# A change to a kernel

A Trainium2 kernel in raw Bass. Each change is traced through the code before it is run; then its result is given, and at the end why.

## The inputs

From the reference program:

~~~python
kernel_name = 'mk_prb_d1_jaxref_r8_21e11b'
~~~

The reference program's inputs, by name, type and shape:

~~~text
L0_attn_x: float32 [8, 512, 128]
L0_attn_Wq: float32 [128, 128]
L0_attn_Wk: float32 [128, 128]
L0_attn_Wv: float32 [128, 128]
L0_attn_Wb: float32 [16, 128]
L0_attn_bb: float32 [16]
L0_attn_Wo: float32 [128, 128]
L0_attn_bo: float32 [128]
L0_attn_scale: float32 [128]
L0_ffn_g1: float32 [128]
L0_ffn_g2: float32 [128]
L0_ffn_wq: float32 [128, 1024]
L0_ffn_wk: float32 [128, 256]
L0_ffn_wv: float32 [128, 256]
L0_ffn_wo: float32 [1024, 128]
L0_ffn_router_w: float32 [128, 8]
L0_ffn_router_b: float32 [8]
L0_ffn_w1: float32 [8, 128, 256]
L0_ffn_w2: float32 [8, 128, 256]
L0_ffn_w3: float32 [8, 256, 128]
~~~

## The kernel

This version passes the check below. Parts that the changes do not touch are left out, as marked.

~~~python
import concourse.bass as bass
from concourse import mybir
from contextlib import ExitStack
F32 = mybir.dt.float32
F32R = mybir.dt.float32r
I32 = mybir.dt.int32
BF16 = mybir.dt.bfloat16
U32 = mybir.dt.uint32
ALU = mybir.AluOpType
ACT = mybir.ActivationFunctionType
AX = mybir.AxisListType
B, T, D = 8, 512, 128
P = 128
NT = T // P
LH, LD = 16, 8
HQ, HKV, HD = 16, 4, 64
G = HQ // HKV
E, HID = 8, 256
CAP = (B * T) // 8
# ... lines 20 to 29 stand in the diff
for _n, _w in CONST:
    COFF[_n] = (_at, _w)
    _at += _w
NCONST = _at
# ... lines 34 to 40 left out
def body_steps():
    side = {n: [] for n in range(HQ)}
    def put(n, at, *steps):
        side[n] += [(at, st) for st in steps]
# ... lines 45 to 47 left out
        later, rel = (n + 1, rel) if n + 1 < HQ else (0, rel - 1)
# ... lines 49 to 76 left out
    put(6, 5, ("P2", -1, 0))
    put(7, 3, ("P3", -1, 0))
# ... lines 79 to 86 stand in the diff
    put(8, 3, ("LM", 1, 0))
    put(9, 1, ("LMR", 1, 0))
# ... lines 89 to 117 left out
    steps = []
# ... lines 119 to 127 left out
        for at, group in enumerate(main):
# ... lines 129 to 146 left out
        self.steps, self.at, self.total = {}, {}, {}
# ... lines 148 to 169 left out
        own = self.at[body].get((name, kind, rel, i))
        if own is not None:
            return self.base(b, body, name) + own
        before = {0: (-1,), 1: (0, 1), B - 1: (1,), B: (B - 1,), -1: ()}[body]
# ... lines 174 to 186 left out
        before = {0: -1, 1: 1, B - 1: 1, B: B - 1}.get(body)
# ... lines 188 to 193 left out
def attention_kernel(nc, x, w_lin, w_lout, w_att, w_out, w_up, w_down, w_router, g1, rows, consts, out):
    ctx = ExitStack()
    with ctx:
        def sb(name, shape, dt=F32):
            return ctx.enter_context(nc.sbuf_tensor(name, shape, dt))
        def sem(name):
            return ctx.enter_context(nc.semaphore(name))
        c_all = sb("c_all", [P, NCONST])
# ... lines 202 to 206 left out
        def const(name):
            a, w = COFF[name]
            return c_all[:, a:a + w]
        def row(name):
            a, w = ROFF[name]
            return rows_sb[:, a:a + w]
# ... lines 213 to 219 left out
        xt = sb("xt", [P, 2, NT, D])
        xn = sb("xn", [P, NT, D])
        xres = sb("xres", [P, NT, D])
        xg = sb("xg", [P, NT, D])
        sq = sb("sq", [P, NT, D])
        st = sb("st", [P, 10, NT])
        xgt = sq[:, :, :].rearrange("p n d -> p (n d)")
# ... lines 227 to 232 left out
        rot = sb("rot", [P, 2, T])
        r_a = sb("r_a", [P, 2, T])
        r_m = sb("r_m", [P, 2, T])
        r_sin = sb("r_sin", [P, 2, T])
        r_swap = sb("r_swap", [P, 2, T])
        row_h = sb("row_h", [P, 2, T], F32R)
        row_l = sb("row_l", [P, 2, T], F32R)
        qk_l = sb("qk_l", [P, 2, T])
# ... lines 241 to 243 left out
        beta_w = sb("beta_w", [P, T])
        vT, z_w, rden_w = r_m[:, 1, :], r_a[:, 0, :], r_a[:, 1, :]
        rden_l = sb("rden_l", [P, NT, LH])
# ... lines 247 to 253 stand in the diff
        qs = sb("qs", [P, NQ, T], F32R)
        v1 = sb("v1", [P, NT * HKV, HD])
        half = sb("half", [P, NT])
        NPT = P * (NT * (NT + 1) // 2)
        NH = 4
# ... lines 259 to 261 left out
        p_area = sb("p_area", [P, NH * NPT])
        prob = p_area[:, :].rearrange("p (a n) -> p a n", a=NH)
        pt = sb("pt", [P, NH, NPT])
# ... lines 265 to 271 stand in the diff
        mi = sb("mi", [P, NT])
        eq = sb("eq", [P, NT, E])
# ... lines 274 to 278 left out
        emi = sb("emi", [P, NT, 2, E])
        tk = sb("tk", [P, 10, NT, 2])
# ... lines 281 to 317 stand in the diff
        s_ed = sem("s_ed")
        s_ea = sem("s_ea")
# ... lines 320 to 345 left out
        s_wr = sem("s_wr")
        s_tr = sem("s_tr")
# ... lines 348 to 355 stand in the diff
        s_top = sem("s_top")
        s_share = sem("s_share")
        s_pick = sem("s_pick")
        s_rk = sem("s_rk")
# ... lines 360 to 375 stand in the diff
        s_ehc = sem("s_ehc")
        s_ehp = sem("s_ehp")
        s_ehg = sem("s_ehg")
        s_eht = sem("s_eht")
# ... lines 380 to 396 stand in the diff
        POFF = [sum(T - P * i for i in range(j)) for j in range(NT)]
        QOFF = [sum(P * (i + 1) for i in range(qt)) for qt in range(NT)]
# ... lines 399 to 402 left out
        def bcast(ap, n):
            return ap.unsqueeze(2).to_broadcast([ap.shape[0], ap.shape[1], n])
        def tile(ap, n):
            return ap[:, n * P:(n + 1) * P]
# ... lines 407 to 419 left out
        def in_rows(b, rel, kind, i, earlier=0):
# ... lines 421 to 432 left out
        def _(sp):
# ... lines 434 to 442 left out
            sp.dma_start(xt[:, 1], xv[1]).then_inc(s_x[1], 16)
            def body(b, which):
                def at(name, kind, rel, i):
                    return order.value(b, which, name, kind, rel, i)
                for kind, rel, i in order.steps[which]:
# ... lines 448 to 452 left out
                    elif kind in ("Q", "K"):
# ... lines 454 to 456 left out
                        for to in range(0, P, HD // 2):
                            of = to ^ (HD // 2)
                            sp.dma_start(r_swap[to:to + HD // 2, r, :], r_sin[of:of + HD // 2, r, :]).then_inc(done, 16)
# ... lines 460 to 468 left out
                    elif kind == "KL":
                        sp.wait_ge(s_low, at("low", kind, rel, i))
                        r = turn_of("K", i)
                        done, _ = in_rows(b, rel, "K", i)
                        for a in range(2):
                            for to in (0, HD):
# ... lines 475 to 537 stand in the diff
                own = pool_own[0]
                for kind, rel, i in order.steps[which]:
                    if kind in ("QR", "KR"):
                        when(pool, *own)
                        own = (s_rot, at("rot", kind, rel, i))
                        pool.wait_ge(s_ed, at("ed", kind[0], rel, i))
# ... lines 544 to 549 stand in the diff
                        r, k = before(pair, 1, HQ // 2)
                        when(pool, s_fill, at("fill", "RR", rel + r, k))
                        nc.gpsimd.tensor_copy(rden_q[:, :, a, :],
                                              rden[:, i % NH, :].unsqueeze(2).to_broadcast([P, NT, HD])).then_inc(s_wr, 1)
                    if kind in ("LR", "ZB"):
# ... lines 555 to 562 left out
                        if kind == "LR":
                            dst = wide[:, :, :].rearrange("p n (h d) -> p n h d", h=LH)
                            part = zb[:, 0].unsqueeze(3).to_broadcast([P, NT, LH, LD])
                        else:
                            dst = wide[:, :, :].rearrange("p n (d h) -> p n d h", h=LH)
                            part = rden_l[:, :, :].unsqueeze(2).to_broadcast([P, NT, LD, LH])
                        nc.gpsimd.tensor_copy(dst, part).then_inc(s_wide, 1)
                    if kind == "LK":
                        pool.wait_ge(s_vrep, 16 * (b + 1))
                        pool.wait_ge(s_lphi, at("lphi", "LE", rel, 1))
                        nc.gpsimd.tensor_tensor(seen[:, i, :], seen[:, i, :], kl, ALU.mult).then_inc(s_kv, 1)
                    if kind in ("LO", "ZO"):
                        pool.wait_ge(s_scan, at("scan", {"LO": "LS", "ZO": "ZS"}[kind], rel, i))
                        mine = seen[:, i, :] if kind == "LO" else z_w
                        nc.gpsimd.tensor_tensor(mine, mine, ql, ALU.mult).then_inc(s_seen, 1)
                    if kind in ROOTS:
                        when(pool, *own)
                        own = (s_rstd, at("rstd", kind, rel, i))
                        pool.wait_ge(s_var, at("var", kind, rel, i))
                        a, o = ROOTS[kind]
# ... lines 583 to 603 stand in the diff
            def split_product(out_, lh, ll, rh, rl):
                nc.tensor.matmul(out_, lh, rh, start=True, stop=False)
                nc.tensor.matmul(out_, lh, rl, start=False, stop=False)
                return nc.tensor.matmul(out_, ll, rh, start=False, stop=True)
            def body(b, which):
                ring = order.ring(b, which)
                def at(name, kind, rel, i):
                    return order.value(b, which, name, kind, rel, i)
                for kind, rel, i in order.steps[which]:
# ... lines 613 to 627 left out
                    if kind == "M":
# ... lines 629 to 631 left out
                        if qt == 0:
                            pe.wait_ge(*in_rows(b, rel, "Q", n // 2))
                            pe.wait_ge(*in_rows(b, rel, "K", n // (2 * G)))
# ... lines 635 to 684 left out
                            last = nc.tensor.transpose(tile(bk, n), src[:, n, :], const("ident"))
# ... lines 686 to 711 left out
                            last = nc.tensor.transpose(tile(bk, n), wide[:, n, :], const("ident"))
# ... lines 713 to 732 left out
                    elif kind == "XF":
                        pe.wait_ge(s_xf, at("xf", "H1R", rel, 0))
                        for n in range(NT):
                            last = nc.tensor.transpose(tile(bk, n), xf[:, n, :], const("ident"))
# ... lines 737 to 748 left out
                            last = nc.tensor.matmul(dst, const("ones"), ohc[:, n, :, :].rearrange("p k e -> p (k e)"),
                                                    start=False, stop=True)
                        last.then_inc(s_fill, 1)
                    elif kind == "RK":
                        pe.wait_ge(s_pick, at("pick", "P3", rel, 0))
                        for n in range(NT):
                            dst = bk[:, n * E:(n + 1) * E]
                            nc.tensor.matmul(dst, const("upto"), pick[:, n, :], start=True, stop=False)
# ... lines 757 to 808 stand in the diff
            nc.scalar.activation(watt_h[:, 0:HQ * HD], watt[:, 0:HQ * HD], ACT.Copy, scale=HD ** -0.5)
            nc.scalar.activation(watt_h[:, HQ * HD:], watt[:, HQ * HD:], ACT.Copy)
            nc.scalar.activation(wlin_h[:, :], wlin[:, :], ACT.Copy).then_inc(s_wsplit, 1)
            def body(b, which):
                ring = order.ring(b, which)
                def at(name, kind, rel, i):
                    return order.value(b, which, name, kind, rel, i)
                def empty(dst, src, step):
                    act.wait_ge(s_fill, at("fill", *step))
                    nc.scalar.activation(dst, src, ACT.Copy).then_inc(s_ea, 1)
                for step in order.steps[which]:
# ... lines 820 to 860 left out
                    elif kind == "XH":
                        act.wait_ge(s_ea, at("ea", "XG", rel, 0))
                        nc.scalar.activation(xg_h[:, :], xgt[:, :], ACT.Copy).then_inc(s_hi, 1)
                    elif kind == "LW":
                        act.wait_ge(s_vst, 16 * (b + 1))
                        when(act, s_fill, at("fill", "CN", rel - 1, 0))
                        act.dma_start(lin_area[:, :], v_rows.rearrange("(h e) t -> h (e t)", e=LD)
                                      .unsqueeze(1).to_broadcast([LH, LD, LD * T])).then_inc(s_vrep, 16)
                    elif kind in ("QH", "KH"):
                        act.wait_ge(s_rot, at("rot", kind[0] + "R", rel, i))
# ... lines 871 to 874 left out
                        nc.scalar.activation(row_h[:, r, :], rot[:, r, :], ACT.Copy).then_inc(s_hi, 1)
                    elif kind == "XG":
                        act.wait_ge(s_fill, at("fill", *step))
                        nc.scalar.activation(xgt[:, :], bk[:, :], ACT.Copy, scale=g1_sb[:, :]).then_inc(s_ea, 1)
                    elif kind == "XR":
                        when(act, s_var, at("var", "H1S", -1, 0))
                        act.wait_ge(s_norm, at("norm", "LNR", rel, 0))
                        nc.scalar.activation(xres[:, :, :], xn[:, :, :], ACT.Copy).then_inc(s_res, 1)
# ... lines 883 to 885 left out
                    elif kind == "EE":
                        act.wait_ge(s_elu, at("elu", *step))
                        nc.scalar.activation(r_m[:, i, :], r_m[:, i, :], ACT.Exp).then_inc(s_eluexp, 1)
                    elif kind == "DX":
                        act.wait_ge(s_dif, at("dif", *step))
                        nc.scalar.activation(tk[:, 0, :, 1], tk[:, 0, :, 0], ACT.Exp).then_inc(s_dexp, 1)
            run_bodies(act, body)
# ... lines 893 to 919 stand in the diff
            links = [0]
            def setup(ins):
# ... lines 922 to 926 left out
            chained = [0]
            last_own = [(s_setup, 1)]
            def body(b, which):
                ring = order.ring(b, which)
                def at(name, kind, rel, i):
                    return order.value(b, which, name, kind, rel, i)
                def link(ins):
                    chained[0] += 1
                    ins.then_inc(s_chain, 1)
                    dve.wait_ge(s_chain, chained[0])
# ... lines 937 to 947 left out
                def root(of, rel, i):
                    dve.wait_ge(s_rstd, at("rstd", of, rel, i))
                    return bcast(st[:, ROOTS[of][1], :], D)
                own = last_own[0]
                for step in order.steps[which]:
                    kind, rel, i = step
                    bk = side_bank[ring[step][0]] if step in ring else None
                    if kind == "M":
                        n, qt = i
                        dve.wait_ge(s_sc, at("sc", *step))
                        v.tensor_reduce(negm[:, n % NH, qt:qt + 1], score_bank[scored(b, rel, n, qt)][:, 0:(qt + 1) * P],
                                        AX.X, ALU.max, negate=True).then_inc(s_mx, 1)
                        continue
                    if kind == "D":
                        dve.wait_ge(s_exp, at("exp", "X", rel, (i, NT - 1)))
                        v.reciprocal(rden[:, i % NH, :], den[:, i % NH, :]).then_inc(s_rden, 1)
                        continue
                    if kind == "V":
# ... lines 966 to 969 left out
                        v.tensor_tensor(oT[:, i % 2, :], bk[:, :], rden_t[:, :], ALU.mult).then_inc(s_ed, 1)
                        continue
                    if kind in ("LS", "ZS"):
# ... lines 973 to 976 left out
                        v.tensor_tensor_scan(mine, beta_w[:, :], seen[:, i, :] if kind == "LS" else kl, 0.0,
                                             ALU.mult, ALU.add).then_inc(s_scan, 1)
# ... lines 979 to 985 stand in the diff
                        dve.wait_ge(s_x[(b + rel) % 2], 16 * ((b + rel) // 2 + 1))
                        when(dve, s_res, at("res", "XR", rel - 1, 0))
# ... lines 988 to 994 left out
                    elif kind == "LNR":
                        v.tensor_tensor(xn[:, :, :], xn[:, :, :], root("LN", rel, i), ALU.mult).then_inc(s_norm, 1)
                        own = (s_norm, at("norm", *step))
                    elif kind == "LM":
                        link(v.tensor_tensor(st[:, 1, :], st[:, 3, :], st[:, 3, :], ALU.mult))
                        link(v.scalar_tensor_tensor(st[:, 1, :], st[:, 0, :], 1.0 / D, st[:, 1, :], ALU.mult, ALU.mult))
                        v.tensor_scalar(st[:, 4, :], st[:, 1, :], 1.0, EPS, ALU.mult, ALU.add).then_inc(s_var, 1)
                        own = (s_var, at("var", *step))
                    elif kind == "LMR":
                        if which == -1:
# ... lines 1005 to 1010 left out
                            v.tensor_tensor(wlin_l[:, :], wlin[:, :], wlin_h[:, :], ALU.subtract).then_inc(s_const, 1)
                        v.tensor_tensor(xg[:, :, :], xn[:, :, :], root("LM", rel, i), ALU.mult).then_inc(s_norm, 1)
# ... lines 1013 to 1061 left out
                    elif kind == "CN":
                        filled(step)
                        dve.wait_ge(s_ea, at("ea", "ZR", rel, 0))
                        v.tensor_tensor(atT[:, :], bk[:, :], rden_w, ALU.mult).then_inc(s_ed, 1)
# ... lines 1066 to 1081 left out
                    elif kind == "LYR":
                        v.tensor_tensor(yl[:, :, :], yl[:, :, :], xt[:, (b + rel) % 2], ALU.add).then_inc(s_la, 1)
                        own = (s_la, at("la", *step))
                    elif kind == "H1":
                        dve.wait_ge(s_wo, at("wo", "WO", rel, HQ // 2 - 1))
                        link(v.tensor_tensor(h1[:, :, :], xres[:, :, :],
                                             wo_bank[:, :].rearrange("p (n d) -> p n d", n=NT), ALU.add))
                        own = (s_chain, chained[0])
# ... lines 1090 to 1097 stand in the diff
                        filled(step)
                        r = turn_of(kind, i)
                        turn, name = before(PROJ.index(f"{kind}{i}"), 2, len(PROJ))
# ... lines 1101 to 1106 left out
                    elif kind in ("QL", "KL"):
                        dve.wait_ge(s_hi, at("hi", kind[0] + "H", rel, i))
                        r = turn_of(kind[0], i)
                        v.tensor_tensor(row_l[:, r, :], rot[:, r, :], row_h[:, r, :], ALU.subtract).then_inc(s_low, 1)
# ... lines 1111 to 1115 left out
                    if kind in ("LG", "G2"):
                        less = const("less").unsqueeze(1).to_broadcast([P, NT, E])
                        for k in (0,) if kind == "LG" else (1,):
# ... lines 1119 to 1123 left out
                            if k == 0:
                                v.scalar_tensor_tensor(lg[:, 1], oh[:, :, 0, :], -3.0e38, lg[:, 0], ALU.mult,
                                                       ALU.add).then_inc(s_top, 1)
# ... lines 1127 to 1129 left out
                    elif kind == "G3":
# ... lines 1131 to 1134 left out
                        v.tensor_tensor(carry[:, :, :], ohc[:, NT - 1], oh[:, NT - 1], ALU.add).then_inc(s_oh, 1)
                        v.tensor_tensor(tk[:, 0, :, 0], mx[:, 1, :], mx[:, 0, :], ALU.subtract).then_inc(s_dif, 1)
                        own = (s_dif, at("dif", "DX", rel, 0))
                    if kind == "PC":
# ... lines 1139 to 1141 left out
                        v.tensor_tensor(pos[:, :, 1, :], cnt[:, :, 1, :], pos[:, :, 0, :], ALU.add).then_inc(s_ed, 1)
                        own = (s_ed, at("ed", *step))
                    elif kind == "P2":
# ... lines 1145 to 1149 left out
                        iota = const("iota").unsqueeze(1).to_broadcast([P, NT, E])
# ... lines 1151 to 1156 left out
                    elif kind == "P3":
                        iota = const("iota").unsqueeze(1).to_broadcast([P, NT, E])
                        v.tensor_copy(pickc[:, 0], pcarry[:, :])
                        link(v.tensor_tensor(pick[:, :, :], iota, tk[:, 3, :, 0:1].to_broadcast([P, NT, E]), ALU.is_equal))
# ... lines 1161 to 1167 stand in the diff
                        fit = tk[:, 1]
                        dve.wait_ge(s_dexp, at("dexp", "DX", rel, 0))
                        link(v.tensor_scalar(tk[:, 5, :, 0], tk[:, 0, :, 1], 1.0, None, ALU.add))
# ... lines 1171 to 1174 left out
                        v.tensor_tensor(tk[:, 9, :, 0], tk[:, 7, :, 0], tk[:, 7, :, 1], ALU.add)
                        link(v.tensor_tensor(tk[:, 9, :, 1], tk[:, 8, :, 0], tk[:, 8, :, 1], ALU.add))
                        own = (s_chain, chained[0])
# ... lines 1178 to 1205 stand in the diff
            c3 = cmp[:, 0:E * B * NT].rearrange("p (e k) -> p e k", e=E)
            step(v.tensor_tensor(c3, bcast(total[:, 0], B * NT),
# ... lines 1208 to 1244 stand in the diff
    ang = np.arange(t, dtype=np.float32)[:, None] * inv.astype(np.float32)[None, :]
    ang = np.concatenate([ang, ang], axis=1)
    sign = np.concatenate([-np.ones(width // 2), np.ones(width // 2)]).astype(np.float32)
    cos, sin = np.cos(ang), np.sin(ang) * sign
    return np.tile(cos.T, (P // width, 1)), np.tile(sin.T, (P // width, 1))
def constants():
# ... lines 1251 to 1258 left out
    none = np.zeros((P, LH))
    c["pair_h"] = np.concatenate([c["pick_h"], none, none, c["pick_h"]], axis=1)
    c["iota"] = np.tile(np.arange(E), (P, 1))
# ... lines 1262 to 1267 stand in the diff
    return np.ascontiguousarray(np.concatenate([c[n] for n, _ in CONST], axis=1).astype(np.float32))
def kernel(**inputs):
    import numpy as np
# ... lines 1271 to 1295 left out
~~~

## The check

Each version is built for the chip and then run in the instruction-level simulator with its race detector on. The run must end, and the outputs must be finite and agree with the reference within bounds. A version can fail by a data race, a semaphore race, a deadlock, NaN or inf, wrong values, a read of memory that it has not written, or a refusal by the build. The simulator fills memory that was never written with NaN and refuses most reads of bytes that still belong to an earlier tile. The race detector takes semaphore waits and drains, with what follows from them, as order. Queue order serves between TensorE's matmuls and transposes, except in the row-tile case below; on another engine it does not order a compute instruction's write after an earlier compute instruction's read, whatever the distance. It also counts as data races, when nothing orders them, two engines on one PSUM bank and 32-partition quadrant, reads included; two matmuls from different row tiles of one tiling mode into one bank and quadrant; and two Pool instructions in which different Q7 cores both read or both write the same 16 partitions, the cores being counted from each operand's start partition. A wait on an engine's compute instruction covers its earlier compute instructions. Most reads of SBUF or PSUM bytes last written under another tensor's name are refused, padding included.

## Change 1, to the kernel above

~~~diff
--- before.py
+++ after.py
@@ -20,10 +20,17 @@
 SG = 4
 NS = -(-(B * NT + E - 1) // SG) * SG
 NG = NS // SG
+MOST = 2 * CAP // P
+REGION = [(E - 1) * MOST] + [e * MOST for e in range(E - 1)]
+SPARE = (E - 1) * MOST + B * NT
+NFILL, FILL = 15, 6
+W = 2 * D + 4
+RING = 4
 EPS = 1e-6
 LN_EPS = 1e-5
 CONST = [("ident", P), ("mask_qk", P), ("upto", P), ("ones", P), ("pick_h", LH),
-         ("pair_h", 64), ("iota", E), ("less", E), ("steps", B * NT), ("tiles", NS),
+         ("pair_h", 64), ("iota", E), ("less", E), ("steps", B * NT), ("tiles", NS), ("ids", B * NT),
+         ("region", E),
          ("cos_l", T), ("sin_l", T), ("cos_s", T), ("sin_s", T)]
 COFF = {}
 _at = 0
@@ -79,8 +86,8 @@
     put(7, 7, ("RA", -1, 0))
     put(8, 5, ("RK", -1, 0))
     put(9, 5, ("RB", -1, 0))
-    put(11, 5, ("RC", -1, 0))
     put(12, 3, ("R2", -1, 0))
+    put(13, 1, ("SC", -1, 0))
     put(6, 7, ("LNA", 1, 0))
     put(7, 5, ("LN", 1, 0))
     put(8, 1, ("LNR", 1, 0))
@@ -247,7 +254,7 @@
         h1 = sb("h1", [P, NT, D])
         atT = sb("atT", [P, T])
         yl = sb("yl", [P, NT, D])
-        ob = sb("ob", [P, NT, D])
+        row_out = sb("row_out", [P, NT, W])
         kh = sb("kh", [P, HKV, T], F32R)
         klo = sb("klo", [P, HKV, T], F32R)
         NQ = 8
@@ -265,7 +272,8 @@
         rden_q = sb("rden_q", [P, NT, 2, HD])
         rden_t = sb("rden_t", [P, T])
         oT = sb("oT", [P, 2, T])
-        xf = sb("xf", [P, NT, D])
+        xf, rest = row_out[:, :, 0:D], row_out[:, :, D:2 * D]
+        share, token = row_out[:, :, 2 * D], row_out[:, :, 2 * D + 1]
         xfT = atT
         lg = sb("lg", [P, 2, NT, E])
         mx = sb("mx", [P, 2, NT])
@@ -281,37 +289,29 @@
         pick = sb("pick", [P, NT, E])
         pickc = sb("pickc", [P, NT, E])
         pcarry = sb("pcarry", [P, E])
-        xf_all = p_area[:, 0:B * NT * D].rearrange("p (n d) -> p n d", d=D)
-        pick_all = sb("pick_all", [P, B * NT, E])
-        rank_all = sb("rank_all", [P, B * NT])
-        share_all = sb("share_all", [P, B * NT])
         total = sb("total", [P, 4, E])
-        slot_f = sb("slot_f", [P, B * NT])
-        slot = sb("slot", [P, B * NT], U32)
-        expert_f = sb("expert_f", [P, NS])
+        slot_f = sb("slot_f", [P, NT])
+        slot = sb("slot", [P, NT], U32)
+        expert_f = sb("expert_f", [P, 3, NS])
         expert = sb("expert", [P, NS], I32)
+        source = sb("source", [P, NS], I32)
         stage = p_area[:, :]
         watt, wlin = stage[:, 0:NW], stage[:, NW:NW + 5 * D + LH]
         wup = lin_area[:, :].rearrange("p (e n) -> p e n", e=E)
         wdown = pt[:, :, :].rearrange("p a n -> p (a n)")[:, 0:E * 2 * D].rearrange("p (e c n) -> p e c n", e=E, c=2)
         cmp = oT[:, :, :].rearrange("p a t -> p (a t)")
-        ob_zero = sb("ob_zero", [P, D])
-        xs, ys = xt[:, 0], yl
-        xsT = h1
-        eht = [xgt, atT[:, :]]
-        yg = [xn, xres]
-        ehc, ehp = (rest.rearrange("p a (k n) -> p (a k) n", n=HID) for rest in (r_a[:, :, :], r_m[:, :, :]))
-        ehg = qk_l[:, :, :].rearrange("p a (k n) -> p (a k) n", n=HID)
-        sorted_x = nc.dram_tensor("sorted_x", (NS * P, D), F32).ap()
-        sorted_y = nc.dram_tensor("sorted_y", (NS * P, D), F32).ap()
-        tokens_x = nc.dram_tensor("tokens_x", (B, P, NT * D), F32).ap()
+        empty_row = sb("empty_row", [P, W])
+        xs = [p_area[:, r * SG * W:(r + 1) * SG * W].rearrange("p (k w) -> p k w", w=W) for r in range(RING)]
+        xsT = [xn, xg]
+        ehc, ehp = (part[:, :, :].rearrange("p a (k n) -> p (a k) n", n=HID) for part in (r_a, r_m))
+        ehg = [part[:, :, :].rearrange("p a (k n) -> p (a k) n", n=HID) for part in (qk_l, rot)]
+        eht = [r_sin, r_swap]
+        sorted_rows = nc.dram_tensor("sorted_rows", (NFILL * FILL * P, W), F32).ap()
         v_rows = nc.dram_tensor("v_rows", (P, T), F32).ap()
-        partial = nc.dram_tensor("partial", (B, P, NT * D), F32).ap()
         bank = [ctx.enter_context(nc.psum_tensor(f"bank{i}", [P, 512], F32)) for i in range(8)]
         s_load = sem("s_load")
         s_late = sem("s_late")
         s_x = [sem("s_x0"), sem("s_x1")]
-        s_out = sem("s_out")
         s_wsplit = sem("s_wsplit")
         s_const = sem("s_const")
         s_fill = sem("s_fill")
@@ -348,8 +348,6 @@
         s_p = sem("s_p")
         s_wo = sem("s_wo")
         s_xf = sem("s_xf")
-        s_xfst = sem("s_xfst")
-        s_xfl = sem("s_xfl")
         s_oh = sem("s_oh")
         s_dif = sem("s_dif")
         s_dexp = sem("s_dexp")
@@ -360,16 +358,13 @@
         s_chain = sem("s_chain")
         s_half = sem("s_half")
         s_setup = sem("s_setup")
-        s_pe_end = sem("s_pe_end")
         s_act_end = sem("s_act_end")
-        s_dve_end = sem("s_dve_end")
         s_zero = sem("s_zero")
         s_tot = sem("s_tot")
-        s_slot = sem("s_slot")
         s_expert = sem("s_expert")
         s_scat = sem("s_scat")
         s_wexp = sem("s_wexp")
-        s_xs = sem("s_xs")
+        s_xs = [sem(f"s_xs{r}") for r in range(RING)]
         s_xst = sem("s_xst")
         s_xstc = sem("s_xstc")
         s_eup = sem("s_eup")
@@ -380,17 +375,11 @@
         s_ehtc = sem("s_ehtc")
         s_ey = sem("s_ey")
         s_ys = sem("s_ys")
-        s_yst = sem("s_yst")
-        s_ysfree = sem("s_ysfree")
-        s_yg = [sem("s_yg0"), sem("s_yg1")]
-        s_pin = sem("s_pin")
-        s_fin = sem("s_fin")
-        s_done = sem("s_done")
+        s_done = [sem(f"s_done{r}") for r in range(RING)]
         block = ctx.enter_context(nc.Block())
         xv = x.rearrange("b (n p) d -> b p n d", p=P)
-        sxv = sorted_x.rearrange("(i k p) d -> i p k d", k=SG, p=P)
-        syv = sorted_y.rearrange("(i k p) d -> i p k d", k=SG, p=P)
-        ov = out.rearrange("b (n p) d -> b p n d", p=P)
+        blocks = sorted_rows.rearrange("(t p) w -> t p w", p=P)
+        out_rows = out.rearrange("b t d -> (b t) d")
         NLOAD, NLATE = 5, 3
         order = Order()
         WQ, WK, WV = 0, 1024, 1280
@@ -475,63 +464,37 @@
                                 of = slice(a * HD, (a + 1) * HD)
                                 sp.dma_start(kh[to:to + HD, 2 * i + a, :].bitcast(F32), row_h[of, r, :].bitcast(F32)).then_inc(done, 16)
                                 sp.dma_start(klo[to:to + HD, 2 * i + a, :].bitcast(F32), row_l[of, r, :].bitcast(F32)).then_inc(done, 16)
-                    elif kind == "LG":
-                        sp.wait_ge(s_xf, at("xf", "H1R", rel, 0))
-                        sp.dma_start(tokens_x[b - 1], xf[:, :, :].rearrange("p n d -> p (n d)")).then_inc(s_xfst, 16)
-                    elif kind == "R2":
-                        sp.wait_ge(s_rk, at("rk", "R2", rel, 0))
-                        sp.dma_start(partial[b - 1], ob[:, :, :].rearrange("p n d -> p (n d)")).then_inc(s_out, 16)
                     elif kind == "LYR" and b + 2 < B:
                         sp.wait_ge(s_la, at("la", "LYR", rel, 0))
                         sp.dma_start(xt[:, b % 2], xv[b + 2]).then_inc(s_x[b % 2], 16)
                     elif kind == "LY" and b == B - 1:
                         sp.wait_ge(s_fill, at("fill", "CN", rel, 0))
                         sp.dma_start(wup[:, :, :], w_up).then_inc(s_wexp, 16)
+                    elif kind == "H1" and which == B:
+                        sp.wait_ge(s_wo, at("wo", "WO", rel, HQ // 2 - 1))
+                        sp.dma_start(wdown[:, :, :, :], w_down.rearrange("e (c p) n -> p e c n", p=P)).then_inc(s_wexp, 16)
             run_bodies(sp, body)
-            sp.wait_ge(s_pe_end, 1)
-            sp.wait_ge(s_xfst, 16 * B)
-            sp.dma_start(xf_all[:, :, :].rearrange("p (b n) d -> p b (n d)", b=B),
-                         tokens_x.rearrange("b p m -> p b m")).then_inc(s_xfl, 16)
-            sp.dma_start(wdown[:, :, :, :], w_down.rearrange("e (c p) n -> p e c n", p=P)).then_inc(s_wexp, 16)
-            sp.nop().then_inc(s_ysfree, 1)
             sp.wait_ge(s_scat, 16 * B * NT)
-            sp.dma_start(xs, sxv[0]).then_inc(s_xs, 16)
-            sp.wait_ge(s_xst, 1)
-            sp.dma_start(xs, sxv[1]).then_inc(s_xs, 16)
-            with sp.Fori(1, NG - 1) as i:
-                sp.wait_ge(s_xst, i + 1)
-                sp.dma_start(xs, sxv[i + 1]).then_inc(s_xs, 16)
-                sp.wait_ge(s_ys, i)
-                sp.dma_start(syv[i - 1], ys[:, :, :]).then_inc(s_yst, 16)
-                sp.wait_ge(s_yst, 16 * i)
-                sp.nop().then_inc(s_ysfree, 1)
-            for i in (NG - 1, NG):
-                sp.wait_ge(s_ys, i)
-                sp.dma_start(syv[i - 1], ys[:, :, :]).then_inc(s_yst, 16)
-                if i < NG:
-                    sp.wait_ge(s_yst, 16 * i)
-                    sp.nop().then_inc(s_ysfree, 1)
-            sp.wait_ge(s_out, 16 * B)
-            sp.dma_start(ob[:, :, :].rearrange("p n d -> p (n d)"), partial[0]).then_inc(s_pin, 16)
-            with sp.Fori(1, B) as i:
-                sp.wait_ge(s_fin, i)
-                sp.dma_start(ov[i - 1], ob[:, :, :]).then_inc(s_done, 16)
-                sp.wait_ge(s_done, 16 * i)
-                sp.dma_start(ob[:, :, :].rearrange("p n d -> p (n d)"), partial[i]).then_inc(s_pin, 16)
-            sp.wait_ge(s_fin, B)
-            sp.dma_start(ov[B - 1], ob[:, :, :]).then_inc(s_done, 16)
-            sp.wait_ge(s_done, 16 * B)
+            sp.wait_ge(s_expert, 1)
+            for i in range(NG):
+                if i >= RING:
+                    sp.wait_ge(s_done[i % RING], 16 * SG * (i // RING))
+                for k in range(SG):
+                    at_ = sp.value_load(source[0:1, i * SG + k:i * SG + k + 1], min_val=0, max_val=SPARE)
+                    sp.dma_start(xs[i % RING][:, k, :], blocks[bass.ds(at_, 1)].rearrange("t p w -> p (t w)"))\
+                        .then_inc(s_xs[i % RING], 16)
+            for r in range(RING):
+                sp.wait_ge(s_done[r], 16 * SG * len(range(r, NG, RING)))
         ROOTS = {"LN": (2, 3), "LM": (4, 5), "H1S": (6, 7), "LYS": (8, 9)}
         @block.gpsimd
         def _(pool):
             nc.gpsimd.memset(half[:, :], -0.5).then_inc(s_half, 1)
             pool.wait_ge(s_half, 1)
-            nc.gpsimd.memset(ob_zero[:, :], 0.0).then_inc(s_half, 1)
+            nc.gpsimd.memset(empty_row[:, :], 0.0).then_inc(s_half, 1)
             pool.wait_ge(s_half, 2)
-            for i in range(NS // SG):
-                pool.dma_start(sxv[i].rearrange("p k d -> p k d"),
-                               ob_zero[:, :].unsqueeze(1).to_broadcast([P, SG, D])).then_inc(s_zero, 16)
-            pool_own = [(s_half, 2)]
+            nc.gpsimd.memset(empty_row[:, 2 * D + 1:2 * D + 2].bitcast(U32), B * T).then_inc(s_half, 1)
+            pool.wait_ge(s_half, 3)
+            pool_own = [(s_half, 3)]
             def body(b, which):
                 def at(name, kind, rel, i):
                     return order.value(b, which, name, kind, rel, i)
@@ -544,6 +507,15 @@
                         pool.wait_ge(*swapped(b, rel, kind[0], i))
                         r = turn_of(kind[0], i)
                         nc.gpsimd.tensor_tensor(rot[:, r, :], rot[:, r, :], r_swap[:, r, :], ALU.add).then_inc(s_rot, 1)
+                    if kind == "D" and which == 0 and 1 <= i <= NFILL:
+                        pool.dma_start(blocks[(i - 1) * FILL:i * FILL].rearrange("t p w -> p t w"),
+                                       empty_row[:, :].unsqueeze(1).to_broadcast([P, FILL, W])).then_inc(s_zero, 16)
+                    if kind == "SC":
+                        pool.wait_ge(s_zero, 16 * NFILL)
+                        pool.wait_ge(s_rk, at("rk", "R2", rel, 0))
+                        for n in range(NT):
+                            pool.indirect_dma_start(sorted_rows[:, :], bass.IndirectOffsetOnAxis(ap=slot[:, n:n + 1], axis=0),
+                                                    row_out[:, n, :], None).then_inc(s_scat, 16)
                     if kind == "D":
                         pool.wait_ge(s_rden, at("rden", kind, rel, i))
                         pair, a = i // 2, i % 2
@@ -583,21 +555,13 @@
                         nc.gpsimd.tensor_tensor(st[:, o, :], st[:, a, :], half[:, :], ALU.pow).then_inc(s_rstd, 1)
                 pool_own[0] = own
             run_bodies(pool, body)
-            pool.wait_ge(s_zero, 16 * (NS // SG))
-            pool.wait_ge(s_slot, 1)
-            pool.wait_ge(s_xfl, 16)
-            for t in range(B * NT):
-                pool.indirect_dma_start(sorted_x[:, :], bass.IndirectOffsetOnAxis(ap=slot[:, t:t + 1], axis=0),
-                                        xf_all[:, t, :], None).then_inc(s_scat, 16)
-            pool.wait_ge(s_yst, 16 * (NS // SG))
-            for i in range(B):
-                if i >= 2:
-                    pool.wait_ge(s_fin, i - 1)
-                for n in range(NT):
-                    t = i * NT + n
-                    pool.indirect_dma_start(yg[i % 2][:, n, :], None, sorted_y[:, :],
-                                            bass.IndirectOffsetOnAxis(ap=slot[:, t:t + 1], axis=0))\
-                        .then_inc(s_yg[i % 2], 16)
+            for i in range(NG):
+                for k in range(SG):
+                    pool.wait_ge(s_ys, i * SG + k + 1)
+                    row_ = xs[i % RING]
+                    pool.indirect_dma_start(out_rows, bass.IndirectOffsetOnAxis(
+                        ap=row_[:, k, 2 * D + 1:2 * D + 2].bitcast(U32), axis=0),
+                        row_[:, k, D:2 * D], None, bounds_check=B * T - 1, oob_is_err=False).then_inc(s_done[i % RING], 16)
         @block.tensor
         def _(pe):
             pe.wait_ge(s_load, 16 * NLOAD)
@@ -757,52 +721,64 @@
                             last = nc.tensor.matmul(dst, const("ones"), pickc[:, n, :], start=False, stop=True)
                         last.then_inc(s_fill, 1)
             run_bodies(pe, body)
-            pe.nop().then_inc(s_pe_end, 1)
+            pe.wait_ge(s_pick, B)
+            nc.tensor.matmul(bank[0][:, 0:E], const("ones"), pcarry[:, :], start=True, stop=True).then_inc(s_tot, 1)
             pe.wait_ge(s_act_end, 1)
-            pe.wait_ge(s_dve_end, 1)
-            nc.tensor.matmul(bank[0][:, 0:E], const("ones"), pcarry[:, :], start=True, stop=True).then_inc(s_tot, 1)
+            pe.wait_ge(s_expert, 1)
             pe.wait_ge(s_wexp, 32)
-            pe.wait_ge(s_expert, 1)
+            expert_of = {}
+            def name_experts(i):
+                for k in range(SG):
+                    expert_of[i, k] = pe.value_load(expert[0:1, i * SG + k:i * SG + k + 1], min_val=0, max_val=E - 1)
             def turn_tokens(i):
-                pe.wait_ge(s_xs, 16 * i + 16)
+                pe.wait_ge(s_xs[i % RING], 16 * SG * (i // RING + 1))
+                if i > 0:
+                    pe.wait_ge(s_xstc, i)
                 for k in range(SG):
-                    last = nc.tensor.transpose(tile(bank[0], k), xs[:, k, :], const("ident"))
+                    last = nc.tensor.transpose(tile(bank[0], k), xs[i % RING][:, k, 0:D], const("ident"))
                 last.then_inc(s_xst, 1)
             def factors(i):
                 pe.wait_ge(s_xstc, i + 1)
                 for k in range(SG):
-                    e = pe.value_load(expert[0:1, bass.ds(i * SG + k, 1)], min_val=0, max_val=E - 1)
-                    nc.tensor.matmul(bank[1 + k][:, :], xsT[:, k, :],
-                                     wup[:, bass.ds(e, 1), :].rearrange("p e n -> p (e n)"),
+                    if i > 0:
+                        pe.wait_ge(s_ehp, (i - 1) * SG + k + 1)
+                    nc.tensor.matmul(bank[1 + k][:, :], xsT[i % 2][:, k, :],
+                                     wup[:, bass.ds(expert_of[i, k], 1), :].rearrange("p e n -> p (e n)"),
                                      start=True, stop=True).then_inc(s_eup, 1)
             def turn_hidden(i):
                 for k in range(SG):
                     pe.wait_ge(s_ehg, i * SG + k + 1)
+                    if i > 0 and k % 2 == 0:
+                        pe.wait_ge(s_ehtc, (i - 1) * 2 + k // 2 + 1)
                     for c in range(2):
                         last = nc.tensor.transpose(bank[5 + k // 2][:, (k % 2) * HID + c * P:(k % 2) * HID + (c + 1) * P],
-                                                   ehg[:, k, c * P:(c + 1) * P], const("ident"))
+                                                   ehg[i % 2][:, k, c * P:(c + 1) * P], const("ident"))
                     if k % 2 == 1:
                         last.then_inc(s_eht, 1)
             def outputs(i):
+                if i > 0:
+                    pe.wait_ge(s_ys, SG * i)
                 for k in range(SG):
-                    e = pe.value_load(expert[0:1, bass.ds(i * SG + k, 1)], min_val=0, max_val=E - 1)
                     pe.wait_ge(s_ehtc, i * 2 + k // 2 + 1)
                     for c in range(2):
                         o = (k % 2) * HID + c * P
-                        last = nc.tensor.matmul(tile(bank[7], k), eht[k // 2][:, o:o + P],
-                                                wdown[:, bass.ds(e, 1), c, :].rearrange("p e n -> p (e n)"),
+                        last = nc.tensor.matmul(tile(bank[7], k), eht[i % 2][:, k // 2, o:o + P],
+                                                wdown[:, bass.ds(expert_of[i, k], 1), c, :].rearrange("p e n -> p (e n)"),
                                                 start=(c == 0), stop=(c == 1))
                 last.then_inc(s_ey, 1)
+            name_experts(0)
             turn_tokens(0)
-            factors(0)
-            with pe.Fori(1, NG) as i:
-                turn_tokens(i)
-                turn_hidden(i - 1)
-                factors(i)
-                outputs(i - 1)
-            turn_hidden(NG - 1)
-            pe.wait_ge(s_ys, NG - 1)
-            outputs(NG - 1)
+            for i in range(NG + 2):
+                if i < NG:
+                    factors(i)
+                if i + 1 < NG:
+                    name_experts(i + 1)
+                if 1 <= i <= NG:
+                    turn_hidden(i - 1)
+                if i + 1 < NG:
+                    turn_tokens(i + 1)
+                if i >= 2:
+                    outputs(i - 2)
         @block.scalar
         def _(act):
             act.wait_ge(s_load, 16 * NLOAD)
@@ -893,27 +869,28 @@
             act.nop().then_inc(s_act_end, 1)
             def tokens(i):
                 act.wait_ge(s_xst, i + 1)
-                nc.scalar.activation(xsT[:, :, :], bank[0][:, :].rearrange("p (k t) -> p k t", k=SG), ACT.Copy)\
+                if i >= 2:
+                    act.wait_ge(s_eup, (i - 1) * SG)
+                nc.scalar.activation(xsT[i % 2][:, :, :], bank[0][:, :].rearrange("p (k t) -> p k t", k=SG), ACT.Copy)\
                     .then_inc(s_xstc, 1)
-            def gelus(i):
+            def first_factor(i, k):
+                act.wait_ge(s_eup, i * SG + k + 1)
+                nc.scalar.activation(ehc[:, k, :], bank[1 + k][:, 0:HID], ACT.Copy).then_inc(s_ehc, 1)
+            def gelu(i, k):
+                act.wait_ge(s_ehp, i * SG + k + 1)
+                if i >= 2:
+                    act.wait_ge(s_eht, (i - 2) * 2 + k // 2 + 1)
+                nc.scalar.activation(ehg[i % 2][:, k, :], ehp[:, k, :], ACT.Gelu).then_inc(s_ehg, 1)
+            tokens(0)
+            for i in range(NG):
+                first_factor(i, 0)
+                first_factor(i, 1)
                 for k in range(SG):
-                    act.wait_ge(s_eup, i * SG + k + 1)
-                    nc.scalar.activation(ehc[:, k, :], bank[1 + k][:, 0:HID], ACT.Copy).then_inc(s_ehc, 1)
-                for k in range(SG):
-                    act.wait_ge(s_ehp, i * SG + k + 1)
-                    nc.scalar.activation(ehg[:, k, :], ehp[:, k, :], ACT.Gelu).then_inc(s_ehg, 1)
-            def keep_outputs(i):
-                act.wait_ge(s_ey, i + 1)
-                act.wait_ge(s_ysfree, i + 1)
-                nc.scalar.activation(ys[:, :, :], bank[7][:, :].rearrange("p (k d) -> p k d", k=SG), ACT.Copy)\
-                    .then_inc(s_ys, 1)
-            tokens(0)
-            gelus(0)
-            with act.Fori(1, NG) as i:
-                tokens(i)
-                gelus(i)
-                keep_outputs(i - 1)
-            keep_outputs(NG - 1)
+                    gelu(i, k)
+                    if k + 2 < SG:
+                        first_factor(i, k + 2)
+                if i + 1 < NG:
+                    tokens(i + 1)
         @block.vector
         def _(dve):
             v = nc.vector
@@ -979,7 +956,7 @@
                         continue
                     if kind in ("LNA", "LN", "LNR", "LM", "LMR", "XN", "XL", "BL", "BE", "LP", "LA", "LE", "ZD", "CN", "LY", "LYS",
                                 "LYM", "LYR", "H1", "H1S", "H1R", "LG", "G2", "G3", "PC", "P2", "P3", "RA", "RK", "RB",
-                                "RC", "R2", "Q", "QL", "K", "KL"):
+                                "R2", "Q", "QL", "K", "KL"):
                         dve.wait_ge(*own)
                     if kind == "LNA":
                         x_b = xt[:, (b + rel) % 2]
@@ -1090,8 +1067,10 @@
                     elif kind == "H1S":
                         own = mean_square(h1[:, :, :], step, EPS)
                     elif kind == "H1R":
-                        link(v.tensor_tensor(xf[:, :, :], h1[:, :, :], root("H1S", rel, i), ALU.mult))
-                        v.tensor_tensor(xf[:, :, :], xf[:, :, :], row("g2").unsqueeze(1).to_broadcast([P, NT, D]),
+                        if b + rel > 0:
+                            dve.wait_ge(s_scat, 16 * NT * (b + rel))
+                        link(v.tensor_tensor(xf, h1[:, :, :], root("H1S", rel, i), ALU.mult))
+                        v.tensor_tensor(xf, xf, row("g2").unsqueeze(1).to_broadcast([P, NT, D]),
                                         ALU.mult).then_inc(s_xf, 1)
                         own = (s_xf, at("xf", *step))
                     elif kind in ("Q", "K"):
@@ -1161,7 +1140,6 @@
                         link(v.tensor_tensor(pickc[:, 1], pcarry[:, :], pick[:, 0], ALU.add))
                         for n in range(2, NT):
                             link(v.tensor_tensor(pickc[:, n], pickc[:, n - 1], pick[:, n - 1], ALU.add))
-                        v.tensor_tensor(pick_all[:, bass.ds(b * NT - NT, NT), :], pick[:, :, :], pick[:, :, :], ALU.max)
                         v.tensor_tensor(pcarry[:, :], pickc[:, NT - 1], pick[:, NT - 1], ALU.add).then_inc(s_pick, 1)
                         own = (s_pick, at("pick", *step))
                     elif kind == "RA":
@@ -1178,28 +1156,26 @@
                     elif kind == "RK":
                         filled(step)
                         emptied(v.tensor_tensor(eq[:, :, :], bk[:, 0:NT * E].rearrange("p (n e) -> p n e", n=NT),
-                                                pick[:, :, :], ALU.mult), step)
-                        v.tensor_reduce(rank_all[:, bass.ds(b * NT - NT, NT)], eq[:, :, :], AX.X, ALU.add)
-                        v.tensor_tensor(share_all[:, bass.ds(b * NT - NT, NT)], tk[:, 9, :, 0], tk[:, 9, :, 0], ALU.max)\
-                            .then_inc(s_share, 1)
+                                                const("region").unsqueeze(1).to_broadcast([P, NT, E]), ALU.add), step)
+                        link(v.tensor_tensor(eq[:, :, :], eq[:, :, :], pick[:, :, :], ALU.mult))
+                        link(v.tensor_reduce(slot_f[:, :], eq[:, :, :], AX.X, ALU.add))
+                        v.tensor_scalar(slot[:, :], slot_f[:, :], -1.0, None, ALU.add)
+                        a = COFF["ids"][0] + (b + rel) * NT
+                        v.tensor_copy(token.bitcast(U32), c_all[:, a:a + NT])
+                        v.tensor_copy(share, tk[:, 9, :, 0]).then_inc(s_share, 1)
                         own = (s_share, at("share", *step))
                     elif kind == "RB":
-                        dve.wait_ge(s_xfst, 16 * b)
-                        link(v.tensor_tensor(xf[:, :, :], xf[:, :, :], tk[:, 9, :, 1:2].to_broadcast([P, NT, D]), ALU.mult))
-                        own = (s_chain, chained[0])
-                    elif kind == "RC":
-                        link(v.tensor_tensor(h1[:, :, :], xf[:, :, :], h1[:, :, :], ALU.add))
+                        for n in range(NT):
+                            last = v.scalar_tensor_tensor(rest[:, n, :], xf[:, n, :], tk[:, 9, n, 1:2], h1[:, n, :],
+                                                          ALU.mult, ALU.add)
+                        link(last)
                         own = (s_chain, chained[0])
                     elif kind == "R2":
-                        if b > 1:
-                            dve.wait_ge(s_out, 16 * (b - 1))
-                        v.tensor_tensor(ob[:, :, :], yl[:, :, :], h1[:, :, :], ALU.add)\
+                        v.tensor_tensor(rest, yl[:, :, :], rest, ALU.add)\
                             .then_inc(s_rk, 1)
                         own = (s_rk, at("rk", *step))
                 last_own[0] = own
             run_bodies(dve, body)
-            dve.wait_ge(s_rk, B)
-            v.nop().then_inc(s_dve_end, 1)
             step = setup
             dve.wait_ge(s_tot, 1)
             step(v.tensor_copy(total[:, 0], bank[0][:, 0:E]))
@@ -1208,37 +1184,45 @@
                                  const("steps").unsqueeze(1).to_broadcast([P, E, B * NT]), ALU.is_gt))
             step(v.tensor_reduce(total[:, 1], c3, AX.X, ALU.add))
             step(v.tensor_tensor_scan(total[:, 2], const("ones")[:, 0:E], total[:, 1], 0.0, ALU.mult, ALU.add))
-            step(v.tensor_tensor(total[:, 3], total[:, 2], total[:, 1], ALU.subtract))
-            step(v.tensor_scalar(total[:, 3], total[:, 3], float(P), -1.0, ALU.mult, ALU.add))
-            c3 = cmp[:, 0:E * B * NT].rearrange("p (t e) -> p t e", e=E)
-            step(v.tensor_tensor(c3, pick_all[:, :, :], total[:, 3].unsqueeze(1).to_broadcast([P, B * NT, E]), ALU.mult))
-            step(v.tensor_reduce(slot_f[:, :], c3, AX.X, ALU.add))
-            step(v.tensor_tensor(slot_f[:, :], slot_f[:, :], rank_all[:, :], ALU.add))
-            v.tensor_copy(slot[:, :], slot_f[:, :]).then_inc(s_slot, 1)
-            dve.wait_ge(s_slot, 1)
+            step(v.scalar_tensor_tensor(total[:, 3], const("region"), 1.0 / P, total[:, 2], ALU.mult, ALU.subtract))
+            step(v.tensor_tensor(total[:, 3], total[:, 3], total[:, 1], ALU.add))
             c3 = cmp[:, 0:E * NS].rearrange("p (t e) -> p t e", e=E)
             step(v.tensor_tensor(c3, bcast(const("tiles"), E), total[:, 2].unsqueeze(1).to_broadcast([P, NS, E]), ALU.is_ge))
-            step(v.tensor_reduce(expert_f[:, :], c3, AX.X, ALU.add))
-            v.tensor_scalar(expert[:, :], expert_f[:, :], float(E - 1), None, ALU.min).then_inc(s_expert, 1)
+            step(v.tensor_reduce(expert_f[:, 0], c3, AX.X, ALU.add))
+            v.tensor_scalar(expert[:, :], expert_f[:, 0], float(E - 1), None, ALU.min)
+            step(v.tensor_tensor(c3, bcast(expert_f[:, 0], E), const("iota").unsqueeze(1).to_broadcast([P, NS, E]),
+                                 ALU.is_equal))
+            step(v.tensor_tensor(c3, c3, total[:, 3].unsqueeze(1).to_broadcast([P, NS, E]), ALU.mult))
+            step(v.tensor_reduce(expert_f[:, 1], c3, AX.X, ALU.add))
+            step(v.tensor_scalar(expert_f[:, 2], expert_f[:, 0], float(E), float(2 * SPARE), ALU.is_ge, ALU.mult))
+            step(v.tensor_tensor(expert_f[:, 1], expert_f[:, 1], expert_f[:, 2], ALU.add))
+            step(v.tensor_tensor(expert_f[:, 1], expert_f[:, 1], const("tiles"), ALU.add))
+            v.tensor_scalar(source[:, :], expert_f[:, 1], float(SPARE), None, ALU.min).then_inc(s_expert, 1)
             def products(i):
                 for k in range(SG):
                     dve.wait_ge(s_ehc, i * SG + k + 1)
+                    if i > 0:
+                        dve.wait_ge(s_ehg, (i - 1) * SG + k + 1)
                     v.tensor_tensor(ehp[:, k, :], bank[1 + k][:, HID:2 * HID], ehc[:, k, :], ALU.mult).then_inc(s_ehp, 1)
             def turned_hidden(i):
                 for k in range(SG // 2):
                     dve.wait_ge(s_eht, i * 2 + k + 1)
-                    v.tensor_copy(eht[k], bank[5 + k][:, :]).then_inc(s_ehtc, 1)
-            products(0)
-            with dve.Fori(1, NG) as i:
-                turned_hidden(i - 1)
-                products(i)
-            turned_hidden(NG - 1)
-            for i in range(B):
-                dve.wait_ge(s_yg[i % 2], 16 * NT * (i // 2 + 1))
-                step(v.tensor_tensor(yg[i % 2][:, :, :], yg[i % 2][:, :, :],
-                                     bcast(share_all[:, i * NT:(i + 1) * NT], D), ALU.mult))
-                dve.wait_ge(s_pin, 16 * (i + 1))
-                v.tensor_tensor(ob[:, :, :], ob[:, :, :], yg[i % 2][:, :, :], ALU.add).then_inc(s_fin, 1)
+                    if i >= 2:
+                        dve.wait_ge(s_ey, i - 1)
+                    v.tensor_copy(eht[i % 2][:, k, :], bank[5 + k][:, :]).then_inc(s_ehtc, 1)
+            def rows_out(i):
+                dve.wait_ge(s_ey, i + 1)
+                for k in range(SG):
+                    row_ = xs[i % RING][:, k, :]
+                    v.scalar_tensor_tensor(row_[:, D:2 * D], tile(bank[7], k), row_[:, 2 * D:2 * D + 1], row_[:, D:2 * D],
+                                           ALU.mult, ALU.add).then_inc(s_ys, 1)
+            for i in range(NG + 2):
+                if i < NG:
+                    products(i)
+                if 1 <= i <= NG:
+                    turned_hidden(i - 1)
+                if i >= 2:
+                    rows_out(i - 2)
 def _rope(width, t):
     import numpy as np
     inv = (1.0 / (np.float32(10000.0) ** (np.arange(0, width, 2, dtype=np.float32) / np.float32(width))))
@@ -1262,6 +1246,8 @@
     c["less"] = c["iota"] - E
     c["steps"] = np.tile(np.arange(B * NT) * P, (P, 1))
     c["tiles"] = np.tile(np.arange(NS), (P, 1))
+    c["ids"] = np.arange(B * NT)[None, :] * P + i[:, None]
+    c["region"] = np.tile(np.array(REGION) * P, (P, 1))
     c["cos_l"], c["sin_l"] = _rope(LD, T)
     c["cos_s"], c["sin_s"] = _rope(HD, T)
     c["sin_s"] = -c["sin_s"]
~~~

### Trace

1. The hunks, in order.
 - Constants: MOST, REGION, SPARE, NFILL and FILL, W = 260, RING; constant columns "ids" and "region".
 - Schedule: RC goes, SC comes at (13, 1).
 - Buffers: ob and xf become row_out [P, 4, 260], with views xf, rest, share and token. pick_all, rank_all, share_all, ob_zero and three DRAM tensors go. empty_row, source and sorted_rows come. xs is a ring in p_area; xsT, ehg and eht are pairs.
 - Semaphores: s_xs and s_done become rings; many others go.
 - SP: wdown loads at H1 of body B; a tail of 40 tile loads follows.
 - Pool: fills at D, scatters at SC, then a scatter into out.
 - PE, ACT and DVE: the expert tail is unrolled and pipelined.
 - DVE: H1R, RK, RB and R2 write row_out; the slot arithmetic is new.

2. Numbers: B*NT = 32, NS = 40, NG = 10, MOST = 8. REGION is 56 for expert 0 and 0, 8, ..., 48 for the others. SPARE = 56 + 32 = 88. The fills cover NFILL*FILL = 90 tiles, so indices 0 to 88 are in bounds. xs needs 4*4*260 = 4160 of p_area's 4*1280 = 5120 columns, which fits.

3. Does SBUF grow? Bytes removed: ob 2048, xf 2048, pick_all 1024, rank_all 128, share_all 128, ob_zero 512, slot_f and slot 224; 6112 in all. Added: row_out 4160, empty_row 1040, expert_f 320, source 160, constants 160; 5840 in all. It shrinks by 272.

4. Is the Python value `b` usable in `if b + rel > 0:` and `a:a + NT`? The passing line `s_x[(b + rel) % 2]` indexes a Python list with it, so it is an integer.

5. Can row_out or slot change under a scatter? H1R waits `s_scat, 16 * NT * (b + rel)`: for token batch 1 that is 64, exactly the four scatters of batch 0, and for batch 7 it is 448. Batch k's scatter starts only after `s_rk`, which DVE raises after that H1R, so later increments cannot fill an earlier count. slot, share and token are rewritten at RK, after H1R. No overlap here.

6. Who writes all the bytes the scatter reads? The source is `row_out[:, n, :]`, columns 0 to 259.
 - `xf` is 0:D, columns 0 to 127, written at H1R.
 - `rest` is D:2*D, columns 128 to 255, written at RB and R2.
 - `share` is column 256 and `token` is column 257, both written at RK.
 - Columns 258 and 259 belong to no view.

7. Might another line fill columns 258 and 259? The name row_out is new, so any write under it must stand in the diff. There it occurs in its allocation, the view definitions and the scatter source. The Pool memsets touch `half` and `empty_row`; empty_row's first memset covers all 260 columns, but of another tensor. `v.tensor_copy(token.bitcast(U32), ...)` writes one 4-byte element per n, so it does not spill. Zero fill of sorted_rows initialises the destination, not the source. Thus the first SC reads eight unwritten bytes in each of the four rows of each partition.

8. Is that read reached? SC first needs `s_zero, 16 * NFILL` = 240. The fills run for D with `which == 0 and 1 <= i <= NFILL`, so heads 1 to 15 must all have their D step in body 0. The lines that place D are left out, and `later, rel = ... else (0, rel - 1)` shows that something of head 15 wraps to the next body. Whether D does cannot be read. If it does, the count stops at 224 and SC hangs; otherwise SC proceeds to the read.

9. Can `bank[0]` be written by the totals matmul while another engine reads it? PE now waits only `s_pick, B`, where it previously waited for ACT's and DVE's ends. The lines assigning bank 0 to scores or side work are left out, so a collision is possible but not shown. DVE's read of the totals precedes `s_expert`, which PE awaits before turn_tokens(0).

10. Does the expert pipeline close? Trip 0: ACT's tokens(0) follows s_xst 1; PE's factors(0) follows s_xstc 1. Middle trip i = 4:
 - factors(4) waits on s_ehp 13 to 16 (products(3)).
 - turn_hidden(3) waits on s_ehg and on s_ehtc for trip 2.
 - turn_tokens(5) waits on s_xs[1] at 128, whose reload waits on s_done[1] at 64. That needs rows_out(1), fed by outputs(1) at PE trip 3.
 - outputs(2) waits on s_ys 8, rows_out(1).
 Last: trip 11 runs outputs(9), waiting on s_ys 36. ACT's tokens(i) waits on `s_eup, (i - 1) * SG`, freeing xsT of i-2. gelu waits on s_eht of i-2, and turned_hidden on s_ey i-1. No cycle appears.

11. Banks in the tail: ACT reads the first half of bank[1+k], DVE reads the second only after s_ehc, and PE rewrites after s_ehp. Banks 5 and 6 are guarded by s_ehtc, and 7 by s_ys. The Trainium skill's PSUM page asks for guarding by bank and quadrant; these waits do it.

12. Does the xs load collide with old p_area traffic? SP waits on s_expert, which follows s_tot, a PE instruction after all bodies; its completion covers PE's earlier reads. wdown overwrites pt only after the last WO, and s_wexp reaches 32 from its two loads.

13. Is the bounded scatter sound? Spare rows carry token id 4096, above `bounds_check=B * T - 1`, and `oob_is_err=False` skips them. Real ids are unique in 0 to 4095, which meets the skill's DMA rule against repeated indices.

14. Build questions: `rearrange("t p w -> p (t w)")` joins a size-one dimension, and 40 value_loads are unrolled on each of SP and PE. Nothing printed shows either refused.

15. Weighing: the unwritten columns 258 and 259 of row_out are certain on every schedule that reaches SC. The possible hang of step 8 would come earlier but rests on an unseen placement, and the bank 0 question likewise. The pad is carried through DRAM to xs and never used arithmetically, so wrong output is not expected. The forecast failure is the read itself, at the first scatter.

Verdict before the run: it reads memory that it has not written, or goes out of bounds (chance of passing: 21 in 100).

### Result

The version read memory that it had not written, or went out of bounds.

~~~text
RuntimeError: Attempt to read data for sbuf tensor row_out (id: 43) accessed memory that's partially uninitialized
~~~

## Trying a fix

Steps 6, 7 and 15 found this fault: the partially uninitialized sbuf tensor row_out has its columns 258 and 259 in no view, yet SC sends `row_out[:, n, :]` whole. A repair can write them once before the first SC; a setup memset keeps W = 260 and the row layout.

~~~diff
--- before.py
+++ after.py
@@ -495,5 +495,7 @@
             nc.gpsimd.memset(empty_row[:, 2 * D + 1:2 * D + 2].bitcast(U32), B * T).then_inc(s_half, 1)
             pool.wait_ge(s_half, 3)
-            pool_own = [(s_half, 3)]
+            nc.gpsimd.memset(row_out[:, :, 2 * D + 2:W], 0.0).then_inc(s_half, 1)
+            pool.wait_ge(s_half, 4)
+            pool_own = [(s_half, 4)]
             def body(b, which):
                 def at(name, kind, rel, i):
~~~

The memset fills the two pad columns of all four rows, Pool waits for it before any scatter, and no later line overwrites or clears them. Every column of the scatter source then has a writer, and DVE writes only other columns. The new count 4 on s_half is carried into pool_own, and no space is added. The remaining risk lies in what the first failure hid: the bank 0 question of step 9 and the long tail. Chance of passing: 66 in 100.

The patched version passed the check.

The run confirms that the pad columns were the fault and that nothing behind them fails the check; the patched version was not run on a chip. The patch cures the fault: it gives the two columns a writer. It adds one small Pool instruction and its wait at setup and keeps the packed rows and the pipelined tail. The same memset could stand on DVE before the first `H1R`.

## Why change 1 failed

The deciding rule is the check's: most reads of memory not written are refused, this scatter's among them, whether or not a result uses the bytes. Before the change the scatter read `xf_all`, whose rows had come by DMA from whole `xf` tiles through `tokens_x`, without a pad.

On a chip, by the code, only the checker objects: stale pad bytes would travel to `sorted_rows` and `xs`, and the tail uses only columns 0 to 257. Not run there.

The trace in hindsight. The forecast was right, and for the right cause. Steps 6 and 7 decided it, by listing the columns the views write against the columns the scatter reads. Step 1 miscounts: four DRAM tensors go, not three, namely `sorted_x`, `sorted_y`, `tokens_x` and `partial`. The forecast does not rest on that count.

Recounted: 6112 bytes removed, 5840 added, 272 less; 4160 of 5120 columns; `s_scat` 64 and 448; `s_zero` 240; `s_ys` 36 at the last trip.

Step 8 (the `D` of head 15) and step 9 (bank 0) rested on left-out lines, and step 14 on unprinted builder rules. The patched version keeps the same fill, bank and load lines and passed, so these doubts are settled for the check: that version has no hang, bank conflict or refusal there.

To carry over. When separate tensors are packed into one padded row that a DMA moves whole, add up the columns its views write against the row width; any column without a writer before the DMA is an uninitialized read for this checker.
